# A change to a kernel

A Trainium2 kernel in Tile. Each change is traced through the code before it is run; then its result is given, and at the end why.

## The inputs

The reference program's inputs, by name, type and shape:

~~~text
x: float32 [1, 384, 192, 192]
L0_conv_w_qkv: float32 [1152, 384]
L0_conv_b_qkv: float32 [1152]
L0_conv_w_dw: float32 [1152, 1, 3, 3]
L0_conv_b_dw: float32 [1152]
L0_conv_w_proj: float32 [384, 384]
L0_conv_b_proj: float32 [384]
L0_conv_temperature: float32 [8, 1, 1]
L0_conv_a1: float32 [1]
L0_conv_a2: float32 [1]
L0_conv_a3: float32 [1]
L0_conv_a4: float32 [1]
L1_conv_w0: float32 [384, 1, 13, 13]
L1_conv_w1: float32 [384, 1, 5, 5]
L1_conv_w2: float32 [384, 1, 7, 7]
L1_conv_w3: float32 [384, 1, 5, 5]
L1_conv_w4: float32 [384, 1, 3, 3]
L1_conv_w5: float32 [384, 1, 3, 3]
L1_conv_w6: float32 [384, 1, 3, 3]
L1_conv_bn0: float32 [4, 384]
L1_conv_bn1: float32 [4, 384]
L1_conv_bn2: float32 [4, 384]
L1_conv_bn3: float32 [4, 384]
L1_conv_bn4: float32 [4, 384]
L1_conv_bn5: float32 [4, 384]
L1_conv_bn6: float32 [4, 384]
~~~

## The kernel

This version passes the check below. Parts that the changes do not touch are left out, as marked.

~~~python
from contextlib import ExitStack
import concourse.bass as bass
import concourse.tile as tile
from concourse import mybir
from concourse._compat import with_exitstack
F32 = mybir.dt.float32
AF = mybir.ActivationFunctionType
ALU = mybir.AluOpType
AX = mybir.AxisListType
PSUM = bass.MemoryType.PSUM
DRAM = bass.MemoryType.DRAM
P = 128
C = 384
NJ = C // P
H = W = 192
HW = H * W
HS = WS = 96
NG = 32
HEADS = 8
CH = C // HEADS
NPR = HEADS // 2
P2 = 2 * CH
KEEP = (CH // 2, CH * 2 // 3, CH * 3 // 4, CH * 4 // 5)
BRANCHES = ((5, 1), (7, 1), (5, 2), (3, 3), (3, 4), (3, 5))
K0 = 13
PAD = K0 // 2
NS = 112
UQ = 4
MR = H // UQ
BR, BC = 8, 16
NT, NBQ = H // BR, W // BC
NQ = MR + 3
NGR = 5
CC = 8
NE = 4
ME = MR // NE
TE = NT // NE
WP = W + 16
ZS = 24 * BC
NL = P2 // NJ
PLACES = [
# ... lines 42 to 46 left out
def tile_attn_then_large_kernel_conv(ctx: ExitStack, tc: tile.TileContext, a: dict, out: bass.AP):
    nc = tc.nc
    x = a["x"]
    const = ctx.enter_context(tc.tile_pool(name="const", bufs=1))
    dram = ctx.enter_context(tc.tile_pool(name="dram", bufs=1, space=DRAM))
    sums = dram.tile([C, HS * WS], F32, name="sums")
    pds = [dram.tile([2, P, HS // 2 * WS], F32, name=f"pd{j}") for j in range(NJ)]
    zds = [dram.tile([P, UQ * 32, ZS], F32, name=f"zd{j}") for j in range(NJ)]
    KX = BC - 1 + K0 + 32 - K0
    wfd = dram.tile([C, KX * K0], F32, name="wfd")
    ident = const.tile([P, P], F32, name="ident")
    CG = C // NG
    MORE = [-P * (j + 1) % CG for j in range(2)]
    gm = const.tile([P, NJ, NG], F32, name="gm")
    gmt = const.tile([NG, C + 2 * P], F32, name="gmt")
    shift = const.tile([P, NJ], F32, name="shift")
    def rsqrt(pool, v, eps, name):
        shape = list(v.shape)
        ve = pool.tile(shape, F32, name=f"{name}_ve")
        nc.vector.tensor_scalar(ve, v, eps, None, ALU.add)
        r = pool.tile(shape, F32, name=f"{name}_r")
# ... lines 68 to 70 left out
        t = pool.tile(shape, F32, name=f"{name}_t")
# ... lines 72 to 76 left out
    def group_stats(pool, psum, mv, name, gw, terms, outs, apart=False):
        ks = [k for k, _ in terms]
        own = slice(ks[0], ks[-1] + 1)
        nk = mv.shape[1]
        def mean_of(r):
            ps = psum.tile([NG, 1], F32, tag="gs", name=f"{name}_ps")
            for k in ks:
                nc.tensor.matmul(ps, lhsT=gw[k], rhs=r[:, k, 0:1], start=(k == ks[0]), stop=(k == ks[-1]))
            return ps
        ps = mean_of(mv)
        mean = pool.tile([NG, 1], F32, name=f"{name}_mean")
        yield
        nc.vector.tensor_copy(mean, ps)
        yield
        pb = psum.tile([P, nk, 1], F32, tag="gs", name=f"{name}_pb")
        for k, j in terms:
            nc.tensor.matmul(pb[:, k], lhsT=gmt[:, j * P : (j + 1) * P], rhs=mean, start=True, stop=True)
        s = pool.tile([P, nk, 1], F32, name=f"{name}_s")
        if apart:
            yield
        nc.vector.tensor_sub(s[:, own], mv[:, own, 0:1], pb[:, own])
        nc.vector.tensor_mul(s[:, own], s[:, own], s[:, own])
        nc.vector.tensor_add(s[:, own], s[:, own], mv[:, own, 1:2])
        yield
        if not apart:
            yield
        pv = mean_of(s)
        var = pool.tile([NG, 1], F32, name=f"{name}_var")
        if apart:
            yield
        nc.vector.tensor_copy(var, pv)
        r = yield from rsqrt(pool, var, 1e-5, name)
        sb = pool.tile([NG, 2], F32, name=f"{name}_sb")
        nc.vector.tensor_copy(sb[:, 0:1], r)
        nc.vector.scalar_tensor_tensor(sb[:, 1:2], mean, -1.0, r, ALU.mult, ALU.mult)
        yield
        if not apart:
            yield
        pc = psum.tile([P, NJ, 2], F32, tag="gs", name=f"{name}_pc")
        for j in outs:
            nc.tensor.matmul(pc[:, j], lhsT=gmt[:, j * P : (j + 1) * P], rhs=sb, start=True, stop=True)
        return pc
    def in_one(gen):
        while True:
            try:
                next(gen)
            except StopIteration as e:
                return e.value
    R = 4
    NB = HS // R
    SR = 2
    ctx_x = ExitStack()
    ax = ctx_x.enter_context(tc.tile_pool(name="ax", bufs=4, side="right"))
    xts = {}
    def load(B, sb):
        row0 = (B % NB * R + sb * SR) * 2
        xt = ax.tile([P, NJ, 2 * SR * W], F32, tag="xt", name=f"xt_{B}_{sb}")
        nc.sync.dma_start(
            out=xt,
            in_=x[:, row0 * W : (row0 + 2 * SR) * W].rearrange("(j p) n -> p j n", p=P),
        )
        xts[B, sb] = xt
    gn0 = const.tile([P, NJ, 2], F32, name="gn0")
    mv0 = const.tile([P, NJ, 2], F32, name="mv0")
    mvx = const.tile([P, 7, 2], F32, name="mvx")
    BY_ACT = (4, 7, 10, 13, 16, 19)
    PART = len(BY_ACT) * R / HS
    PARTS = (1 - PART, PART)
    terms = [(0, NJ), (1, 0), (2, 0), (3, NJ + 1), (4, 1), (5, 1), (6, 2)]
    ctx_v, ctx_a, ctx_qk = ExitStack(), ExitStack(), ExitStack()
    vpool = ctx_v.enter_context(tc.tile_pool(name="vpool", bufs=1))
    v = vpool.tile([P, NJ, HS, WS], F32, name="v")
    ssq = vpool.tile([P, 2 * NJ, NB], F32, name="ssq")
    bd = vpool.tile([P, NPR, P], F32, name="bd")
    aq = ctx_a.enter_context(tc.tile_pool(name="aq", bufs=1))
    NM = 3 * NJ
    nqk = 2 * NJ
    bq = aq.tile([P, NM], F32, name="bq")
    wd = aq.tile([P, NM, 9], F32, name="wd")
    bdw = aq.tile([P, NM], F32, name="bdw")
    wqk = aq.tile([P, NJ, 2 * C], F32, name="wqk")
    wqkv = a["wqkvT"].rearrange("(j p) o -> p j o", p=P)
    gps = ctx_a.enter_context(tc.tile_pool(name="gram", bufs=1, space=PSUM))
    gram = gps.tile([2 * CH, NPR, 2 * CH], F32, name="gram")
    qkvps = ctx_a.enter_context(tc.tile_pool(name="qkvps", bufs=2, space=PSUM))
    free = v.rearrange("p j h w -> p (j h w)")
    ZQ = 32 * NJ // NB
    FB = R * 2 * W
    HB = FB // 2
    NKEEP = 2
    EARLY = [(B, m) for B in range(6) for m in range(NJ)]
    LATE = 2
    o = 3 * ZQ * K0 * BC + 7 * BC
    kept = {}
    for j in range(2):
        for b in range(EARLY[-1][0] + 1 - NKEEP):
            kept[j, b] = free[:, o : o + FB]
            o += FB
    halves = [t[:, HB:] for t in kept.values()]
    begun = {}
    o_spare = o
    for key in EARLY:
        if halves and key[0] >= NKEEP:
            begun[key] = halves.pop(0)
        else:
            begun[key] = free[:, o : o + HB]
            o += HB
    spares = []
# ... lines 185 to 190 left out
    def halved(t):
        return t.rearrange("p (r w) -> p r w", r=SR)
    filled = []
    def fill(B, m, sb):
        if sb == 0 and (B, m) in begun:
            ps = qkvps.tile([P, SR, 512], F32, tag="qkv", name="qkv")
            nc.scalar.copy(ps[:, :, : 2 * W], halved(begun[B, m]))
            filled.append(ps)
    summed = set()
    def in_first(B, sb, j):
        return j < 2 if B < NKEEP else sb * NJ + j < 4
    def sum_up(t, xs, B, sb, j):
        xv = xs.rearrange("p (r y w x) -> p r y w x", r=SR, y=2, x=2)
        nc.gpsimd.tensor_add(t, xv[:, :, 0, :, 0], xv[:, :, 0, :, 1])
        nc.gpsimd.tensor_add(t, t, xv[:, :, 1, :, 0])
        nc.gpsimd.tensor_add(t, t, xv[:, :, 1, :, 1])
        o = (B % NB * R + sb * SR) * WS
        nc.gpsimd.dma_start(
            out=sums[j * P : (j + 1) * P, o : o + SR * WS], in_=t.rearrange("p r w -> p (r w)")
        )
        summed.add((B, sb, j))
    ctx_m = ExitStack()
    ctx_m.enter_context(tc.manual_schedule())
    with (
        tc.tile_pool(name="s1", bufs=1) as s1,
        tc.tile_pool(name="sx", bufs=1) as sx,
        tc.tile_pool(name="s_ps", bufs=2, space=PSUM) as s_ps,
    ):
        bn = s1.tile([P, NJ, 4, 7], F32, name="bn")
# ... lines 220 to 225 left out
        FX = NKEEP * FB
        NX = (HW - FX) // FB
        NS0 = 2 * 2 * 2
        ring += [sx.tile([P, FB], F32, name=f"xs{n}") for n in range(5)]
        stats = s1.tile([P, NJ, NS0 + NX * (FB // 512), 6], F32, name="stats")
        wf = s1.tile([P, NJ, KX, K0], F32, name="wf")
        nc.gpsimd.memset(wf, 0.0)
        wbs = []
        for i, (k, _) in enumerate(((K0, 1),) + BRANCHES):
            wb = s1.tile([P, NJ, k, k], F32, name=f"wb{i}")
            nc.gpsimd.dma_start(
                out=wb.rearrange("p j a b -> p j (a b)"), in_=a[f"w{i}"].rearrange("(j p) s -> p j s", p=P)
            )
            wbs.append(wb)
        xss, waiting = {}, list(range(NJ * NX))
        def load_blocks():
            while waiting:
                n = waiting[0]
                j, b = divmod(n, NX)
                if (j, b) in kept:
                    xs = kept[j, b]
                elif ring:
                    xs = ring.pop(0)
                else:
                    return
                eng = nc.scalar if n < 8 else nc.gpsimd if n % 2 == 1 else nc.sync
                eng.dma_start(out=xs, in_=x[j * P : (j + 1) * P, FX + b * FB : FX + (b + 1) * FB])
                xss[waiting.pop(0)] = xs
                if len(xss) == 2:
                    yield
        loading = load_blocks()
        next(loading)
        scale = in_one(rsqrt(s1, bn[:, :, 3, :], 1e-5, "bn"))
        nc.vector.tensor_mul(scale, scale, bn[:, :, 0, :])
        sh = s1.tile([P, NJ, 7], F32, name="sh")
        nc.vector.tensor_mul(sh, bn[:, :, 2, :], scale)
        nc.vector.tensor_sub(sh, bn[:, :, 1, :], sh)
        nc.vector.tensor_reduce(shift, sh, AX.X, ALU.add)
        assert next(loading, loading) is loading
        nc.gpsimd.dma_start(out=gm, in_=a["gm"].rearrange("(j p) g -> p j g", p=P))
        nc.gpsimd.dma_start(out=gmt[:, :C], in_=a["gmt"])
        nc.gpsimd.dma_start(out=ident, in_=a["ident"])
        nc.gpsimd.dma_start(out=bq[:, :nqk], in_=a["b_qkv"][:, :nqk])
        nc.gpsimd.dma_start(
            out=wd[:, :nqk], in_=a["w_dw"][: nqk * P].rearrange("(m p) t -> p m t", p=P)
        )
        nc.gpsimd.dma_start(out=bdw[:, :nqk], in_=a["b_dw"][:, :nqk])
        gwt = s1.tile([P, 2 * NJ - 2, NG], F32, name="gw")
        gw = []
        for j in range(2):
            e = stats[:, j].rearrange("p n s -> p (n s)")
            gw += [e[:, -3 * NG : -2 * NG], gwt[:, 2 * j], gwt[:, 2 * j + 1]]
        gw.append(gm[:, 2])
        def merge():
            c0 = BC - 1
            for j in range(NJ):
                nc.gpsimd.tensor_scalar(wf[:, j, c0 : c0 + K0, :], wbs[0][:, j], scale[:, j, 0:1], None, ALU.mult)
                yield
                for i, (k, r) in enumerate(BRANCHES):
                    o = PAD - r * (k - 1) // 2
                    n = r * (k - 1) + 1
                    zv = wf[:, j, c0 + o : c0 + o + n : r, o : o + n : r]
                    wb = wbs[i + 1][:, j]
                    nc.gpsimd.tensor_scalar(wb, wb, scale[:, j, i + 1 : i + 2], None, ALU.mult)
                    nc.gpsimd.tensor_add(zv, zv, wb)
                    yield
                if j > 0:
                    continue
                for jj in range(2):
                    g = P * (jj + 1) // CG
                    nc.gpsimd.memset(gw[3 * jj], 0.0)
                    nc.gpsimd.memset(gw[3 * jj][:, g : g + 1], MORE[jj] / P / CG)
                    for q, part in enumerate(PARTS):
                        nc.gpsimd.tensor_scalar(gw[3 * jj + 1 + q], gm[:, jj], part, None, ALU.mult)
                    yield
                    k = P * (jj + 1) - 1
                    nc.gpsimd.tensor_copy(
                        gmt[:, C + jj * P : C + (jj + 1) * P], gmt[:, k : k + 1].to_broadcast([NG, P])
                    )
                    yield
        merging = merge()
        def sum_one():
            if early_sums:
                t, B, sb, j = early_sums.pop(0)
                o = NJ * HS * WS - (len(early_sums) % 2 + 1) * SR * WS
                sum_up(free[:, o : o + SR * WS].rearrange("p (r w) -> p r w", r=SR), t, B, sb, j)
        def rows_stats(n):
            xt = xts[n // 2, n % 2]
            for j in range(NJ):
                nc.vector.bn_stats(stats[:, j, 2 * n, :], xt[:, j, :512])
                nc.vector.bn_stats(stats[:, j, 2 * n + 1, :], xt[:, j, 512:])
        def ready(B, sb, j):
            t = xts[B, sb][:, j] if B < NKEEP else kept[j, B - NKEEP][:, :HB]
            nc.scalar.activation(t, t, AF.Identity, bias=gn0[:, j, 1:2], scale=gn0[:, j, 0:1])
            early_sums.append((t, B, sb, j))
            pieces[B, sb, j] = t
        def multiply(B, m, js, ps=None):
            start = ps is None
            if start:
                ps = qkvps.tile([P, SR, 512], F32, tag="qkv", name="qkv")
            for r in range(SR):
                for j in js:
                    nc.tensor.matmul(
                        ps[:, r, : 2 * W],
                        lhsT=wqk[:, j, m * P : (m + 1) * P],
                        rhs=pieces[B, 0, j][:, r * 2 * W : (r + 1) * 2 * W],
                        start=(start and j == js[0]),
                        stop=(j == js[-1]),
                        skip_group_check=not start,
                    )
            return ps
        def put_by(B, m, ps):
            nc.scalar.copy(halved(begun[B, m]), ps[:, :, : 2 * W])
        def first_chunk():
            pc = yield from group_stats(s1, s_ps, mvx, "ga", gw, terms[:3], (0,), True)
            yield
            nc.vector.tensor_copy(gn0[:, 0], pc[:, 0])
            yield
            blocks = sorted({B for B, _ in EARLY if B >= NKEEP})
            ready(blocks[0], 0, 0)
            for B, m in EARLY:
                if B < NKEEP:
                    continue
                ps = multiply(B, m, (0,))
                if m == 0 and B + 1 in blocks:
                    ready(B + 1, 0, 0)
                if m > 0 and B - NKEEP < 2 * NKEEP // (NJ - 1) and m < NJ:
                    n = (B - NKEEP) * (NJ - 1) + m - 1
                    ready(n // 2, n % 2, 0)
                put_by(B, m, ps)
                yield
                yield
        def early():
            pc = yield from group_stats(s1, s_ps, mvx, "ge", gw, terms[1:6], (1,), True)
            yield
            nc.vector.tensor_copy(gn0[:, 1], pc[:, 1])
            ready(0, 0, 1)
            for n, (B, m) in enumerate(EARLY):
                if m == 0 and B < EARLY[-1][0]:
                    ready(B + 1, 0, 1)
                ps = multiply(B, m, (0, 1)) if B < NKEEP else multiply(B, m, (1,), filled.pop(0))
                if n + 1 == NKEEP * NJ:
                    fill(*EARLY[n + 1], 0)
                if n == len(EARLY) - 1:
                    yield True
                put_by(B, m, ps)
                if NKEEP * NJ - 1 <= n < len(EARLY) - 2:
                    fill(*EARLY[n + 2], 0)
                if n < NKEEP:
                    ready(n, 1, 1)
                if n >= len(EARLY) - LATE - 1:
                    yield True
        def normalize(B, sb, j):
            xt = xts[B, sb]
            nc.scalar.activation(xt[:, j], xt[:, j], AF.Identity, bias=gn0[:, j, 1:2], scale=gn0[:, j, 0:1])
        early_sums, pieces = [], {}
        begin, first = first_chunk(), early()
        going = False
        pivot = s1.tile([P, 2, 2], F32, name="pivot")
        acc = s1.tile([P, 2, len(BY_ACT), 2], F32, name="acc")
        done = [NS0] * NJ
        for n in range(NJ * NX):
            if n in (1, 3, 5, 7):
                rows_stats(n // 2)
            j, b = divmod(n, NX)
            xt = xss.pop(n)
            if j < 2 and b in BY_ACT:
                sums2 = acc[:, j, BY_ACT.index(b)]
                nc.scalar.activation(xt, xt, AF.Identity, bias=pivot[:, j, 0:1], accum_out=sums2[:, 0:1])
                nc.scalar.activation(xt, xt, AF.Square, accum_out=sums2[:, 1:2])
            else:
                for q in range(FB // 512):
                    nc.vector.bn_stats(stats[:, j, done[j], :], xt[:, q * 512 : (q + 1) * 512])
                    done[j] += 1
                    if j == 1:
                        next(begin, None)
                    if j == 2 and not going:
                        going = next(first)
                if j < 2 and b == 0:
                    nc.vector.bn_aggr(pivot[:, j], stats[:, j, NS0 : done[j]].rearrange("p n s -> p (n s)"))
                    nc.vector.tensor_scalar(pivot[:, j, 0:1], pivot[:, j, 0:1], -1.0, None, ALU.mult)
            if (j, b) not in kept:
                ring.append(xt)
            for _ in load_blocks():
                pass
            next(merging, None)
            if going and n % 2 == 1:
                sum_one()
            if j < 2 and b == NX - 16:
                w = P * (j + 1)
                nc.scalar.dma_start(
                    out=spares[j], in_=x[w : w + MORE[j], :].rearrange("c (k n) -> (c k) n", k=P // MORE[j])
                )
                nc.scalar.dma_start(out=wqk[:, j, :C], in_=wqkv[:, j, :C])
            if j < 2 and b == NX - 6:
                k = HW * MORE[j] // P // 384
                sy = stats[:, j, -k:]
                for q in range(k):
                    nc.vector.bn_stats(sy[:, q, :], spares[j][:, q * 384 : (q + 1) * 384])
                nc.vector.bn_aggr(mvx[:, 3 * j, :], sy.rearrange("p n s -> p (n s)"))
            if b == NX - 1:
                nc.vector.bn_aggr(
                    mvx[:, (1, 4, 6)[j], :], stats[:, j, : done[j]].rearrange("p n s -> p (n s)")
                )
                if j < 2:
                    m = mvx[:, 3 * j + 2, :]
                    nc.vector.tensor_reduce(m, acc[:, j].rearrange("p n s -> p s n"), AX.X, ALU.add)
                    nc.vector.tensor_scalar(m, m, 1.0 / len(BY_ACT) / FB, None, ALU.mult)
                    t = s1.tile([P, 1], F32, name=f"sq{j}")
                    nc.vector.tensor_mul(t, m[:, 0:1], m[:, 0:1])
                    nc.vector.tensor_sub(m[:, 1:2], m[:, 1:2], t)
                    nc.vector.tensor_sub(m[:, 0:1], m[:, 0:1], pivot[:, j, 0:1])
        nc.sync.dma_start(out=wqk[:, 2, :C], in_=wqkv[:, 2, :C])
        nc.sync.dma_start(out=wqk[:, :, C:], in_=wqkv[:, :, C : 2 * C])
        nc.sync.dma_start(
            out=wfd.rearrange("(j p) s -> p j s", p=P), in_=wf.rearrange("p j x y -> p j (x y)")
        )
        last = group_stats(s1, s_ps, mvx, "g0", gw, terms[4:], (2,))
        for _ in range(5):
            next(last)
        next(first)
        pc = in_one(last)
        nc.vector.tensor_copy(gn0[:, 2:], pc[:, 2:])
        normalize(0, 0, 2)
        next(first)
        fill(0, 0, 0)
        normalize(0, 1, 2)
        next(first)
        assert next(first, first) is first
    mv1 = const.tile([P, NJ, 2], F32, name="mv1")
    pre = const.tile([P, NJ, 2], F32, name="pre")
    bpj = const.tile([P, NJ], F32, name="bpj")
    quarter = const.tile([P, NJ], F32, name="quarter")
    ctx_l1 = ExitStack()
    with ctx_v:
        NEG = -(2.0**127)
        a2 = ctx_a.enter_context(tc.tile_pool(name="a2", bufs=1))
        aw = ctx_a.enter_context(tc.tile_pool(name="aw", bufs=1))
        a1 = ctx_qk.enter_context(tc.tile_pool(name="a1", bufs=1))
        trps = ctx_qk.enter_context(tc.tile_pool(name="trps", bufs=2, space=PSUM))
        jps = ctx_qk.enter_context(tc.tile_pool(name="jps", bufs=1, space=PSUM))
        wv = a2.tile([P, NJ, C], F32, name="wv")
        def load_v(c):
            m = nqk + c
            for q, n, ch in PLACES[c]:
                nc.sync.dma_start(out=wv[:, :, c * P + q : c * P + q + n], in_=wqkv[:, :, 2 * C + ch : 2 * C + ch + n])
                mm, p = divmod(2 * C + ch, P)
                nc.sync.dma_start(out=bq[q : q + n, m : m + 1], in_=a["b_qkv"][p : p + n, mm : mm + 1])
                nc.sync.dma_start(out=bdw[q : q + n, m : m + 1], in_=a["b_dw"][p : p + n, mm : mm + 1])
                nc.sync.dma_start(out=wd[q : q + n, m, :], in_=a["w_dw"][2 * C + ch : 2 * C + ch + n, :])
        gap = free[:, 3 * ZQ * K0 * BC : 3 * ZQ * K0 * BC + 7 * BC]
        nc.gpsimd.memset(gap, 0.0)
        def clear(n):
            j, n = divmod(n, 2 * UQ)
            u, below = divmod(n, 2)
            o, k = ((4 + u + K0) * BC, 7 - u) if below else (0, 4 + u)
            zd = zds[j]
            nc.gpsimd.dma_start(
                out=bass.AP(
                    zd.tensor, zd.offset + u * 32 * ZS + o, [[UQ * 32 * ZS, P], [ZS, 32], [1, k * BC]]
                ),
                in_=gap[:, : k * BC].unsqueeze(1).to_broadcast([P, 32, k * BC]),
            )
        pool_t = []
        for m in range(NM):
            pt = (a1 if m < 2 * NJ else a2).tile([P, R + 2, WS + 2], F32, name=f"pooled{m}")
# ... lines 492 to 495 left out
        def rows(b):
            k0 = 1 if b == 0 else 0
            return k0, R - k0, R - k0 + (1 if b == NB - 1 else 0)
        accs = {}
        def normalize(B, sb, j):
            if B < NKEEP and j < 2 or B == 0:
                return
            xt = xts[B, sb]
            nc.scalar.activation(xt[:, j], xt[:, j], AF.Identity, bias=gn0[:, j, 1:2], scale=gn0[:, j, 0:1])
        def add_up(B, sb, j):
            if in_first(B % NB, sb, j) == (B < NB) and (B, sb, j) not in summed:
                t = aw.tile([P, SR, WS], F32, tag="sum", name="sum", bufs=2)
                sum_up(t, xts[B, sb][:, j], B, sb, j)
        def project(B, m, sb):
# ... lines 510 to 512 left out
            else:
                ps = qkvps.tile([P, SR, 512], F32, tag="qkv", name="qkv")
# ... lines 515 to 527 left out
        def pool(m, sb, ps):
            mx = aw.tile([P, SR, WS], F32, tag="mx", name="mx", bufs=2)
            nc.vector.tensor_reduce(
                mx,
                ps[:, :, : 2 * W].rearrange("p r (y w x) -> p r w y x", y=2, x=2),
                AX.XY,
                ALU.max,
            )
            k = 2 + sb * SR
            nc.scalar.activation(
                pool_t[m][:, k : k + SR, 1 : 1 + WS], mx, AF.Identity, bias=bq[:, m : m + 1]
            )
        def begin(b, m):
# ... lines 541 to 544 left out
            else:
                acc = a1.tile([P, R + 1, WS], F32, name=f"acc_{b}_{m}", tag="acc", bufs=8)
# ... lines 547 to 568 left out
        def end(b, m):
            if m < 2 * NJ:
                na = rows(b)[2]
                junk = jps.tile([P, R + 1, WS], F32, name=f"junk_{b}_{m}", tag="junk")
                nc.scalar.activation(
                    junk[:, :na], accs[b, m][:, :na], AF.Square, accum_out=ssq[:, m, b : b + 1]
                )
            if b < NB - 1:
                pt = pool_t[m]
                nc.scalar.copy(pt[:, 0:2, 1 : 1 + WS], pt[:, R : R + 2, 1 : 1 + WS])
        def turn(b, i):
            n = min(P, rows(b)[2] * WS - i * P)
            qk = []
            for s in range(2):
                ps = trps.tile([P, C], F32, tag="tr", name="tr")
                for j in range(NJ):
                    acc = accs[b, s * NJ + j].rearrange("p r w -> p (r w)")
                    nc.tensor.transpose(ps[:n, j * P : (j + 1) * P], acc[:, i * P : i * P + n], ident)
                t = a1.tile([P, C], F32, tag=f"qk{s}", name=f"qk{s}")
                nc.scalar.copy(t[:n], ps[:n])
                qk.append(t)
            return qk, n, (b, i) == (0, 0), (b, i) == (NB - 1, chunks(NB - 1) - 1)
        def chunks(b):
            return -(-rows(b)[2] * WS // P)
        def add_gram(qk, n, first, last):
            for pr in range(NPR):
                cols = slice(pr * 2 * CH, (pr + 1) * 2 * CH)
                nc.tensor.matmul(
                    gram[:, pr, :],
                    lhsT=qk[0][:n, cols],
                    rhs=qk[1][:n, cols],
                    start=(first and pr == 0),
                    stop=(last and pr == NPR - 1),
                    skip_group_check=True,
                )
# ... lines 604 to 629 left out
        def attend(c1, c_ps):
            half = c1.tile([P2, 2], F32, name="half")
            nc.sync.dma_start(out=half, in_=a["half"])
            shid = c1.tile([P, 3 * P], F32, name="shid")
            nc.sync.dma_start(out=shid, in_=a["shid"])
            temp = c1.tile([P2, NPR], F32, name="temp")
# ... lines 636 to 641 left out
            gain = c1.tile([P2, len(KEEP)], F32, name="gain")
# ... lines 643 to 645 left out
            wide = c1.tile([P2, NPR, P], F32, name="wide")
            nc.gpsimd.memset(wide, 0.0)
            nc.gpsimd.memset(bd, 0.0)
            some = [c1.tile([P2, NPR, 8], F32, name=f"some{n}") for n in range(2)]
# ... lines 650 to 652 left out
            ss = c1.tile([P, 2 * NJ], F32, name="ss")
# ... lines 654 to 656 left out
            rn = c1.tile([P, 2 * NJ], F32, name="rn")
# ... lines 658 to 660 left out
            t = c1.tile([P, 2 * NJ], F32, name="rnt")
# ... lines 662 to 667 left out
            rb = c1.tile([P, NJ, P2], F32, name="rb")
# ... lines 669 to 671 left out
            rkp = c_ps.tile([P2, C], F32, name="rkp", tag="att")
            for j in range(NJ):
                nc.tensor.matmul(rkp[:, j * P : (j + 1) * P], lhsT=rb[:, j], rhs=ident, start=True, stop=True)
            rqp = c_ps.tile([P2, NPR], F32, name="rqp", tag="att")
# ... lines 676 to 686 left out
            rk = c1.tile([P2, NPR, P2], F32, name="rk")
            nc.scalar.copy(rk.rearrange("p a b -> p (a b)"), rkp)
            yield
            rqt = c1.tile([P2, NPR], F32, name="rqt")
            nc.vector.tensor_copy(rqt, rqp)
            gs = c1.tile([P2, NPR, P2], F32, name="gs")
            nc.vector.tensor_mul(gs, gram, rk)
            yield
            s = c1.tile([P2, NPR, CH], F32, name="s")
# ... lines 696 to 702 left out
            mx = c1.tile([P2, NPR], F32, name="mxs")
            nc.vector.tensor_reduce(mx, s, AX.X, ALU.max)
            e = c1.tile([P2, NPR, CH], F32, name="e")
# ... lines 706 to 708 left out
            at = c1.tile([P2, NPR, CH], F32, name="at")
            def soft(i, left):
                me = c1.tile([P2, NPR, CH], F32, name=f"me{i}")
                nc.vector.scalar_tensor_tensor(me, left, NEG, e, ALU.is_equal, ALU.mult)
                zs = c1.tile([P2, NPR], F32, name=f"zs{i}")
# ... lines 714 to 725 left out
            top = c1.tile([P2, NPR, 8], F32, name="top")
            for i, kk in enumerate(KEEP):
                while taken < kk:
                    n = min(8, kk - taken)
                    rest = c1.tile([P2, NPR, CH], F32, name=f"left{i}_{taken}")
# ... lines 731 to 738 left out
                    left, taken = rest, taken + n
                yield from soft(i, left)
            def places(pr):
                if pr == NJ:
                    return [(0, P2, 0)]
                return [(q, n, ch - pr * P2) for q, n, ch in PLACES[pr][:-1]]
            for pr in range(NPR):
                for q, n, o in places(pr):
                    for h in range(2):
                        lo, hi = max(o, h * CH), min(o + n, (h + 1) * CH)
                        if lo < hi:
                            nc.vector.tensor_scalar(
                                wide[:, pr, q + lo - o : q + hi - o],
                                at[:, pr, lo - h * CH : hi - h * CH],
                                half[:, h : h + 1],
                                None,
                                ALU.mult,
                            )
                yield
            yield
            for pr in range(NPR):
                bp = c_ps.tile([P, P2], F32, name=f"bdp{pr}", tag="att")
                k = P if pr < NJ else P2
                nc.tensor.matmul(bp[:k], lhsT=wide[:, pr, :k], rhs=ident[:P2, :P2], start=True, stop=True)
                yield
                for q, n, o in places(pr):
                    nc.scalar.copy(bd[:k, pr, q : q + n], bp[:k, o : o + n])
                yield
        late = {}
        def at(step, f, *args):
            late.setdefault(step, []).append((f, args))
        turned = []
        def turn_next(b, i):
            turned.append(turn(b, i))
        def gram_next():
            add_gram(*turned.pop(0))
        attention = []
        def begin_attention():
            ctx_qk.close()
            c1 = ctx_qk.enter_context(tc.tile_pool(name="c1", bufs=1))
            c_ps = ctx_qk.enter_context(tc.tile_pool(name="c_ps", bufs=2, space=PSUM))
            attention.append(attend(c1, c_ps))
        turns = [m + s * NJ for m in range(NJ) for s in range(2)] + [2 * NJ + m for m in range(NJ)]
        steps = [
            (B, u, turns[(2 * NJ if B >= NB else 0) + u // 2], u % 2)
            for B in range(2 * NB)
            for u in range(2 * NJ if B >= NB else 4 * NJ)
        ]
        with ctx_m:
            for sb in range(2):
                for j in range(NJ):
                    normalize(0, sb, j)
                    add_up(0, sb, j)
            for s, (B, u, m, sb) in enumerate(steps):
                b = B % NB
                if u == 0 and 1 <= B < 2 * NB - 1:
                    for i in range(2):
                        load(B + 1, i)
                for f, args in late.pop(s, ()):
                    f(*args)
                if attention:
                    next(attention[0], None)
                ps = project(B, m, sb)
                if s + 1 < len(steps):
                    n = steps[s + 1]
                    fill(n[0], n[2], n[3])
                pool(m, sb, ps)
                if B < NB and u == 4:
                    clear(b)
                if B < NB and u == 8:
                    strip(b)
                if 8 <= s < 8 + NJ:
                    load_v(s - 8)
                if B + 1 < 2 * NB:
                    ahead = (u - 6,) if B < NB else (2 * u - 6, 2 * u - 5)
                    for n in ahead:
                        if 0 <= n < 2 * NJ:
                            normalize(B + 1, *divmod(n, NJ))
                            at(s + 1, add_up, B + 1, *divmod(n, NJ))
                if sb == 1:
                    at(s + 1, begin, b, m)
                    for h in range(2):
                        at(s + 2 + h, taps, b, m, h)
                    at(s + 4, end, b, m)
                    if m == 2 * NJ - 1:
                        for i in range(chunks(b)):
                            at(s + 4 + i, turn_next, b, i)
                            at(s + 5 + i, gram_next)
                        if b == NB - 1:
# ... lines 828 to 835 left out
        RB = 4
        NBK = RB * WS
        NBB = HS // RB
        b2 = ctx_v.enter_context(tc.tile_pool(name="b2", bufs=1))
        wp = b2.tile([P, NJ, C], F32, name="wp")
        stats_s = b2.tile([P, NJ, NBB, 6], F32, name="stats_s")
        smj = {}
        def load_sum(n):
            i, b = divmod(n, NBB)
            smj[n] = b2.tile([P, NBK], F32, tag="smj", name=f"smj_{n}", bufs=5)
            nc.sync.dma_start(out=smj[n], in_=sums[i * P : (i + 1) * P, b * NBK : (b + 1) * NBK])
        with (
            tc.tile_pool(name="bx", bufs=3) as bx,
            tc.tile_pool(name="bg", bufs=3) as bg,
            tc.tile_pool(name="b1", bufs=1) as b1,
            tc.tile_pool(name="b1_ps", bufs=2, space=PSUM) as b1_ps,
        ):
            nc.sync.dma_start(out=bpj, in_=a["b_proj"])
            def load_sums(b):
                sm = bx.tile([P, NJ - 1, NBK], F32, tag="sm", name=f"sm_{b}")
                nc.sync.dma_start(
                    out=sm, in_=sums[P:, b * NBK : (b + 1) * NBK].rearrange("(j p) n -> p j n", p=P)
                )
                return sm
            def sum_stats(b):
                sm = sms.pop(0)
                for j in range(1, NJ):
                    nc.vector.bn_stats(stats_s[:, j, b, :], sm[:, j - 1])
            heads = [slice(NL * c, NL * c + NL) for c in range(NJ)]
            def of_block(c, b):
                return v[:, c, b * RB : (b + 1) * RB, :].rearrange("p r w -> p (r w)")
            def gather(b):
                hx = b1.tile([P2, NBK], F32, tag="hx", name=f"hx_{b}", bufs=3)
                for c, p in enumerate(heads):
                    nc.gpsimd.tensor_copy(hx[p], of_block(c, b)[p])
                return hx
            with tc.manual_schedule():
                t = b1.tile([P, NJ], F32, name="t")
                nc.vector.reciprocal(t, gn0[:, :, 0])
                nc.vector.tensor_scalar(quarter, t, 0.25, None, ALU.mult)
                nc.vector.tensor_mul(t, t, gn0[:, :, 1])
                nc.vector.tensor_sub(pre[:, :, 0], bpj, t)
                nc.vector.memset(mv1, 1.0)
                d = b1.tile([P, 2, 1], F32, name="d")
                nc.vector.tensor_sub(d, mvx[:, 1:5:3, 0:1], mvx[:, 2:6:3, 0:1])
                nc.vector.tensor_mul(d, d, d)
                nc.vector.tensor_scalar(d, d, PART * (1 - PART), None, ALU.mult)
                for q, part in enumerate(PARTS):
                    nc.vector.scalar_tensor_tensor(d, mvx[:, q + 1 : q + 5 : 3, 1:2], part, d, ALU.mult, ALU.add)
                nc.vector.tensor_copy(mv0[:, :2, 1:2], d)
                nc.vector.tensor_copy(mv0[:, 2, 1:2], mvx[:, 6, 1:2])
                hxs = [gather(b) for b in range(2)]
                sms = [load_sums(b) for b in range(2)]
                for c in range(NJ):
                    for q, n, ch in PLACES[c]:
                        nc.sync.dma_start(out=wp[q : q + n, c, :], in_=a["wprojT"][ch : ch + n, :])
                for b in range(NBB):
                    if b + 2 < NBB:
                        hxs.append(gather(b + 2))
                    if b >= 2:
                        sum_stats(b - 2)
                        sms.append(load_sums(b))
                    pss = []
                    for c in range(NPR):
                        k = P if c < NJ else P2
                        ps = b1_ps.tile([P, NBK], F32, tag=f"av{c}", name="av")
                        nc.tensor.matmul(
                            ps[:k],
                            lhsT=bd[:k, c, :k],
                            rhs=of_block(c, b) if c < NJ else hxs.pop(0),
                            start=True,
                            stop=True,
                        )
                        pss.append(ps)
                    for c in range(NJ):
                        nc.scalar.activation(of_block(c, b), pss[c], AF.Gelu)
                    g = bg.tile([P2, NBK], F32, tag="gx", name=f"gx_{b}")
                    nc.scalar.activation(g, pss[NJ][:P2], AF.Gelu)
                    for c, p in enumerate(heads):
                        if c == 0:
                            nc.scalar.copy(of_block(c, b)[p], g[p])
                        else:
                            nc.vector.tensor_copy(of_block(c, b)[p], g[p])
                for b in range(NBB - 2, NBB):
# ... lines 920 to 922 left out
        NK = C // CC
        KK = P // CC
        l1 = ctx_l1.enter_context(tc.tile_pool(name="l1", bufs=1, side="right"))
        l1a = ctx_l1.enter_context(tc.tile_pool(name="l1a", bufs=1, side="right"))
        d1 = ctx_l1.enter_context(tc.tile_pool(name="d1", bufs=1, side="right"))
        d_ps = ctx_l1.enter_context(tc.tile_pool(name="d_ps", bufs=1, space=PSUM))
        l_ps = ctx_l1.enter_context(tc.tile_pool(name="l_ps", bufs=4, space=PSUM))
        par = l1.tile([P, KK, NJ, 2], F32, name="par")
        edge = l1.tile([P, 2, KK, NJ, 2], F32, name="edge")
        cb = l1.tile([P, C], F32, name="cb")
        xn, xp = [], []
        def patches(pool, i):
            t = pool.tile([P, ME + 1, WP], F32, name=f"xn{i}")
            nc.gpsimd.memset(t[:, :, :PAD], 0.0)
            nc.gpsimd.memset(t[:, :, PAD + W :], 0.0)
            xn.append(t)
            t = pool.tile([P, CC, NQ, NBQ], F32, name=f"xp{i}")
            xp.append(t)
        def xn_of(k):
            return xn[max(0, k - 1) % 2]
        patches(l1, 0)
        mask = l1.tile([P, UQ, BC], F32, name="mask")
        nc.vector.tensor_copy(mask, ident.rearrange("p (u c) -> p u c", u=UQ)[:, :, PAD : PAD + BC])
        sdb = l1.tile([P, C], F32, name="sdb")
        inside = d1.tile([P, 2], F32, name="inside")
# ... lines 948 to 952 left out
        of = d1.tile([P, KK], F32, name="of")
        nc.vector.tensor_reduce(of, idv, AX.X, ALU.add)
        nth = d1.tile([P, CC], F32, name="nth")
        nc.vector.tensor_reduce(nth, ident.rearrange("p (k c) -> p c k", c=CC), AX.X, ALU.add)
        spread = d1.tile([P, UQ, CC, NE], F32, name="spread")
# ... lines 958 to 960 left out
        def derive(i, stats):
            mvs = d1.tile([P, 2], F32, name="mvs", tag="mvs")
            nc.vector.bn_aggr(mvs, stats_s[:, i].rearrange("p n s -> p (n s)"))
            t = d1.tile([P, 1], F32, name="t", tag="t")
# ... lines 965 to 967 left out
            mvt = d1.tile([P, 2], F32, name="mvt", tag="mvt")
# ... lines 969 to 979 left out
            chp = d1.tile([P, nj, 2], F32, name="chp", tag="chp")
            nc.vector.tensor_copy(chp, pc[:, own])
            sd = d1.tile([P, nj], F32, name="sd", tag="sd")
            nc.vector.reciprocal(sd, chp[:, :, 0])
            mean = d1.tile([P, nj], F32, name="mean", tag="mean")
# ... lines 985 to 987 left out
            dd = d1.tile([P, KK, nj * 2], F32, name="dd", tag="dd")
# ... lines 989 to 993 left out
            sv = d1.tile([P, 2, nj, P], F32, name="sv", tag="sv")
# ... lines 995 to 998 left out
            pp = d_ps.tile([P, KK, nj * 2], F32, tag="gs", name=f"pp{i}")
# ... lines 1000 to 1007 left out
            ps = d_ps.tile([P, 2, nj, P], F32, tag="gs", name=f"shp{i}")
# ... lines 1009 to 1023 left out
        def rotate(kind, k, turn, shape, n):
            pool, bufs = (l1a, 1) if turn % n == 0 else (pools["more"], n - 1)
            return pool.tile(shape, F32, tag=kind, name=f"{kind}_{k}", bufs=bufs)
# ... lines 1027 to 1061 left out
        def load_taps(k, eng=nc.sync, n=CC):
            wt = taps[k] = rotate("wt", k, k, [P, CC, ZS], 3)
            j, kk = divmod(k, KK)
            for c in range(0, CC, n):
                c0 = kk * CC + c
                eng.dma_start(out=wt[:, c : c + n], in_=zds[j][c0 : c0 + n].rearrange("c p z -> p c z"))
                yield
        def patch(k, lo=0, hi=CC):
            for c in range(lo, hi):
                cc = k * CC + c
                w = taps[k][:, c, 10 * BC : 14 * BC]
                nc.vector.scalar_tensor_tensor(
                    w, mask.rearrange("p u x -> p (u x)"), sdb[:, cc : cc + 1], w, ALU.mult, ALU.add
                )
        def residual(k, eng=nc.gpsimd, n=ME + 1):
            for m0 in range(0, ME + 1, n):
                m1 = min(m0 + n, ME + 1)
                rv = raws[k][:, m0:m1].rearrange("p m (w x) -> p (m w) x", x=2)
                uv = ups[k][:, m0:m1].rearrange("p m w -> p (m w)")
                eng.tensor_add(rv, rv, uv.unsqueeze(2).to_broadcast([P, (m1 - m0) * WS, 2]))
                yield
        def normalize1(k, i):
            j, kk = divmod(k, KK)
            raw, t = raws[k], xn_of(k)
            m0, m1, pr = ((1, ME, par), (0, 1, edge[:, 0]), (ME, ME + 1, edge[:, 1]))[i]
            nc.scalar.activation(
                t[:, m0:m1, PAD : PAD + W],
                raw[:, m0:m1],
                AF.Identity,
                bias=pr[:, kk, j, 1:2],
                scale=pr[:, kk, j, 0:1],
            )
# ... lines 1094 to 1107 left out
        def convolve(k, c, co):
            wt, d = taps[k], xp[k % 2]
            ps = l_ps.tile([P, NT, NBQ], F32, tag="conv", name="conv")
# ... lines 1111 to 1122 left out
        def finish(k, co, lo, n=TE, engines=(nc.gpsimd,)):
            o = lo.tile([P, TE, 2, W], F32, tag="o", name=f"o_{k}")
# ... lines 1125 to 1143 left out
        def all_of(gen):
            for _ in gen:
                pass
        running = []
        def advance():
            for g in list(running):
                if next(g, running) is running:
                    running.remove(g)
        with (
            tc.tile_pool(name="by", bufs=3) as by,
            tc.tile_pool(name="b2_ps", bufs=3, space=PSUM) as b2_ps,
        ):
            stats1 = l1.tile([P, NJ, NBB, 6], F32, name="stats_t")
            with tc.manual_schedule():
                for n in range(NJ * NBB):
# ... lines 1159 to 1164 left out
                    ps = b2_ps.tile([P, NBK], F32, tag="pj", name="pj")
# ... lines 1166 to 1173 left out
                    pj = by.tile([P, 2, RB // 2, WS], F32, tag="pjs", name="pjs", bufs=6)
# ... lines 1175 to 1180 left out
                    t = by.tile([P, NBK], F32, tag="cell", name="cell", bufs=1)
# ... lines 1182 to 1223 left out
    with (
        tc.tile_pool(name="l2", bufs=1) as l2,
        tc.tile_pool(name="more", bufs=1) as more,
        tc.tile_pool(name="lo", bufs=2) as lo,
    ):
        pools["more"] = more
        with tc.manual_schedule():
# ... lines 1231 to 1234 left out
            for k in range(NK):
# ... lines 1236 to 1240 left out
                co = lo.tile([P, CC, NT, NBQ], F32, tag="co", name=f"co_{k}")
# ... lines 1242 to 1260 left out
def kernel(**inputs):
# ... lines 1262 to 1264 left out
    def get(name):
        return np.asarray(inputs[name])
# ... lines 1267 to 1294 left out
    for name, v in arrays.items():
        aps[name] = nc.dram_tensor(f"in_{name}", v.shape, mybir.dt.from_np(v.dtype), kind="ExternalInput").ap()
    out = nc.dram_tensor("out_0", (C, H, W), F32, kind="ExternalOutput").ap()
# ... lines 1298 to 1302 left out
~~~

## The check

Each version is built for the chip and then run in the instruction-level simulator with its race detector on. The run must end, and the outputs must be finite and agree with the reference within bounds. A version can fail by a data race, a semaphore race, a deadlock, NaN or inf, wrong values, a read of memory that it has not written, or a refusal by the build. The simulator fills memory that was never written with NaN and refuses most reads of bytes that still belong to an earlier tile. Tile gives a tile its slot at its first write; tiles of one tag take their slots in the order in which the code first writes them, while other ready work may be reordered; a deadlock over slots is found when the kernel is built. The race detector takes semaphore waits and drains, with what follows from them, as order. Queue order serves between TensorE's matmuls and transposes, except in the row-tile case below; on another engine it does not order a compute instruction's write after an earlier compute instruction's read, whatever the distance. It also counts as data races, when nothing orders them, two engines on one PSUM bank and 32-partition quadrant, reads included; two matmuls from different row tiles of one tiling mode into one bank and quadrant; and two Pool instructions in which different Q7 cores both read or both write the same 16 partitions, the cores being counted from each operand's start partition. A wait on an engine's compute instruction covers its earlier compute instructions. Most reads of SBUF or PSUM bytes last written under another tensor's name are refused, padding included.

## Change 1, to the kernel above

~~~diff
--- before.py
+++ after.py
@@ -138,11 +138,11 @@
         xts[B, sb] = xt
     gn0 = const.tile([P, NJ, 2], F32, name="gn0")
     mv0 = const.tile([P, NJ, 2], F32, name="mv0")
-    mvx = const.tile([P, 7, 2], F32, name="mvx")
-    BY_ACT = (4, 7, 10, 13, 16, 19)
-    PART = len(BY_ACT) * R / HS
-    PARTS = (1 - PART, PART)
-    terms = [(0, NJ), (1, 0), (2, 0), (3, NJ + 1), (4, 1), (5, 1), (6, 2)]
+    mvx = const.tile([P, 11, 2], F32, name="mvx")
+    OF = (0, 4, 7)
+    BY_ACT = ((4, 7, 10, 13, 16, 19),) * 2 + ((1, 7),)
+    PARTS = [(1 - (len(bs) + 1) * R / HS, R / HS, len(bs) * R / HS) for bs in BY_ACT]
+    terms = [(OF[j] + q, j if q else NJ + j) for j in range(NJ) for q in range(j // 2, 4)]
     ctx_v, ctx_a, ctx_qk = ExitStack(), ExitStack(), ExitStack()
     vpool = ctx_v.enter_context(tc.tile_pool(name="vpool", bufs=1))
     v = vpool.tile([P, NJ, HS, WS], F32, name="v")
@@ -270,12 +270,15 @@
             out=wd[:, :nqk], in_=a["w_dw"][: nqk * P].rearrange("(m p) t -> p m t", p=P)
         )
         nc.gpsimd.dma_start(out=bdw[:, :nqk], in_=a["b_dw"][:, :nqk])
-        gwt = s1.tile([P, 2 * NJ - 2, NG], F32, name="gw")
-        gw = []
-        for j in range(2):
+        gwt = s1.tile([P, 2, NG], F32, name="gw")
+        e = bn.rearrange("p j q i -> p (j q i)")
+        gw = [gwt[:, 0], gwt[:, 1], e[:, :NG], e[:, NG : 2 * NG]]
+        for j in range(NJ):
             e = stats[:, j].rearrange("p n s -> p (n s)")
-            gw += [e[:, -3 * NG : -2 * NG], gwt[:, 2 * j], gwt[:, 2 * j + 1]]
-        gw.append(gm[:, 2])
+            gw += [e[:, -36 - n * NG : -36 - (n - 1) * NG] for n in (1, 2)] if j < 2 else [e[:, -NG:]]
+        o = NJ * HS * WS - 2 * SR * WS
+        gw += [free[:, o - n * NG : o - (n - 1) * NG] for n in (1, 2)]
+        gw = dict(zip((k for k, _ in terms), gw))
         def merge():
             c0 = BC - 1
             for j in range(NJ):
@@ -291,13 +294,13 @@
                     yield
                 if j > 0:
                     continue
+                for k, jj in terms:
+                    if jj < NJ:
+                        nc.gpsimd.tensor_scalar(gw[k], gm[:, jj], PARTS[jj][k - OF[jj] - 1], None, ALU.mult)
                 for jj in range(2):
                     g = P * (jj + 1) // CG
-                    nc.gpsimd.memset(gw[3 * jj], 0.0)
-                    nc.gpsimd.memset(gw[3 * jj][:, g : g + 1], MORE[jj] / P / CG)
-                    for q, part in enumerate(PARTS):
-                        nc.gpsimd.tensor_scalar(gw[3 * jj + 1 + q], gm[:, jj], part, None, ALU.mult)
-                    yield
+                    nc.gpsimd.memset(gw[OF[jj]], 0.0)
+                    nc.gpsimd.memset(gw[OF[jj]][:, g : g + 1], MORE[jj] / P / CG)
                     k = P * (jj + 1) - 1
                     nc.gpsimd.tensor_copy(
                         gmt[:, C + jj * P : C + (jj + 1) * P], gmt[:, k : k + 1].to_broadcast([NG, P])
@@ -337,7 +340,7 @@
         def put_by(B, m, ps):
             nc.scalar.copy(halved(begun[B, m]), ps[:, :, : 2 * W])
         def first_chunk():
-            pc = yield from group_stats(s1, s_ps, mvx, "ga", gw, terms[:3], (0,), True)
+            pc = yield from group_stats(s1, s_ps, mvx, "ga", gw, terms[:4], (0,), True)
             yield
             nc.vector.tensor_copy(gn0[:, 0], pc[:, 0])
             yield
@@ -356,7 +359,7 @@
                 yield
                 yield
         def early():
-            pc = yield from group_stats(s1, s_ps, mvx, "ge", gw, terms[1:6], (1,), True)
+            pc = yield from group_stats(s1, s_ps, mvx, "ge", gw, terms[1:8], (1,), True)
             yield
             nc.vector.tensor_copy(gn0[:, 1], pc[:, 1])
             ready(0, 0, 1)
@@ -381,16 +384,29 @@
         early_sums, pieces = [], {}
         begin, first = first_chunk(), early()
         going = False
-        pivot = s1.tile([P, 2, 2], F32, name="pivot")
-        acc = s1.tile([P, 2, len(BY_ACT), 2], F32, name="acc")
+        pivot = s1.tile([P, NJ, 2], F32, name="pivot")
+        acc = s1.tile([P, NJ, len(BY_ACT[0]), 2], F32, name="acc")
+        def aggregate(j, q, n0, n1):
+            nc.vector.bn_aggr(mvx[:, OF[j] + q], stats[:, j, n0:n1].rearrange("p n s -> p (n s)"))
         done = [NS0] * NJ
         for n in range(NJ * NX):
             if n in (1, 3, 5, 7):
                 rows_stats(n // 2)
             j, b = divmod(n, NX)
             xt = xss.pop(n)
-            if j < 2 and b in BY_ACT:
-                sums2 = acc[:, j, BY_ACT.index(b)]
+            if b == NX - 1:
+                n0 = done[j]
+                aggregate(j, 1, 0, n0)
+                na = len(BY_ACT[j])
+                m = mvx[:, OF[j] + 3, :]
+                nc.vector.tensor_reduce(m, acc[:, j, :na].rearrange("p n s -> p s n"), AX.X, ALU.add)
+                nc.vector.tensor_scalar(m, m, 1.0 / na / FB, None, ALU.mult)
+                t = s1.tile([P, 1], F32, name="sq")
+                nc.vector.tensor_mul(t, m[:, 0:1], m[:, 0:1])
+                nc.vector.tensor_sub(m[:, 1:2], m[:, 1:2], t)
+                nc.vector.tensor_sub(m[:, 0:1], m[:, 0:1], pivot[:, j, 0:1])
+            if b in BY_ACT[j]:
+                sums2 = acc[:, j, BY_ACT[j].index(b)]
                 nc.scalar.activation(xt, xt, AF.Identity, bias=pivot[:, j, 0:1], accum_out=sums2[:, 0:1])
                 nc.scalar.activation(xt, xt, AF.Square, accum_out=sums2[:, 1:2])
             else:
@@ -401,7 +417,7 @@
                         next(begin, None)
                     if j == 2 and not going:
                         going = next(first)
-                if j < 2 and b == 0:
+                if b == 0:
                     nc.vector.bn_aggr(pivot[:, j], stats[:, j, NS0 : done[j]].rearrange("p n s -> p (n s)"))
                     nc.vector.tensor_scalar(pivot[:, j, 0:1], pivot[:, j, 0:1], -1.0, None, ALU.mult)
             if (j, b) not in kept:
@@ -422,25 +438,15 @@
                 sy = stats[:, j, -k:]
                 for q in range(k):
                     nc.vector.bn_stats(sy[:, q, :], spares[j][:, q * 384 : (q + 1) * 384])
-                nc.vector.bn_aggr(mvx[:, 3 * j, :], sy.rearrange("p n s -> p (n s)"))
+                nc.vector.bn_aggr(mvx[:, OF[j], :], sy.rearrange("p n s -> p (n s)"))
             if b == NX - 1:
-                nc.vector.bn_aggr(
-                    mvx[:, (1, 4, 6)[j], :], stats[:, j, : done[j]].rearrange("p n s -> p (n s)")
-                )
-                if j < 2:
-                    m = mvx[:, 3 * j + 2, :]
-                    nc.vector.tensor_reduce(m, acc[:, j].rearrange("p n s -> p s n"), AX.X, ALU.add)
-                    nc.vector.tensor_scalar(m, m, 1.0 / len(BY_ACT) / FB, None, ALU.mult)
-                    t = s1.tile([P, 1], F32, name=f"sq{j}")
-                    nc.vector.tensor_mul(t, m[:, 0:1], m[:, 0:1])
-                    nc.vector.tensor_sub(m[:, 1:2], m[:, 1:2], t)
-                    nc.vector.tensor_sub(m[:, 0:1], m[:, 0:1], pivot[:, j, 0:1])
+                aggregate(j, 2, n0, done[j])
         nc.sync.dma_start(out=wqk[:, 2, :C], in_=wqkv[:, 2, :C])
         nc.sync.dma_start(out=wqk[:, :, C:], in_=wqkv[:, :, C : 2 * C])
         nc.sync.dma_start(
             out=wfd.rearrange("(j p) s -> p j s", p=P), in_=wf.rearrange("p j x y -> p j (x y)")
         )
-        last = group_stats(s1, s_ps, mvx, "g0", gw, terms[4:], (2,))
+        last = group_stats(s1, s_ps, mvx, "g0", gw, terms[5:], (2,))
         for _ in range(5):
             next(last)
         next(first)
@@ -452,6 +458,7 @@
         normalize(0, 1, 2)
         next(first)
         assert next(first, first) is first
+        assert next(begin, begin) is begin
     mv1 = const.tile([P, NJ, 2], F32, name="mv1")
     pre = const.tile([P, NJ, 2], F32, name="pre")
     bpj = const.tile([P, NJ], F32, name="bpj")
@@ -772,6 +779,27 @@
             turned.append(turn(b, i))
         def gram_next():
             add_gram(*turned.pop(0))
+        def input_variance():
+            d = aw.tile([P, NJ, 2], F32, name="d")
+            d2 = aw.tile([P, NJ, 2], F32, name="d2")
+            e = aw.tile([P, NJ, 1], F32, name="e")
+            for js in (slice(0, 2), slice(2, NJ)):
+                p, n = PARTS[js.start], js.stop - js.start
+                mv = mvx[:, OF[js.start] :][:, : 4 * n].rearrange("p (j q) s -> p j q s", q=4)
+                yield nc.vector.tensor_sub(d[:, js], mv[:, :, 2:4, 0], mv[:, :, 1:2, 0].to_broadcast([P, n, 2]))
+                yield nc.vector.tensor_mul(d2[:, js], d[:, js], d[:, js])
+                var = mv0[:, js, 1:2]
+                yield nc.vector.tensor_scalar(e[:, js], d[:, js, 0:1], p[1], None, ALU.mult)
+                yield nc.vector.scalar_tensor_tensor(
+                    e[:, js], d[:, js, 1:2], p[2], e[:, js], ALU.mult, ALU.add
+                )
+                yield nc.vector.tensor_mul(e[:, js], e[:, js], e[:, js])
+                yield nc.vector.scalar_tensor_tensor(
+                    var, mv[:, :, 1:2, 1], p[0], e[:, js], ALU.mult, ALU.subtract
+                )
+                for q in range(2):
+                    for t in (mv[:, :, 2 + q : 3 + q, 1], d2[:, js, q : q + 1]):
+                        yield nc.vector.scalar_tensor_tensor(var, t, p[1 + q], var, ALU.mult, ALU.add)
         attention = []
         def begin_attention():
             ctx_qk.close()
@@ -785,6 +813,9 @@
             for u in range(2 * NJ if B >= NB else 4 * NJ)
         ]
         with ctx_m:
+            variance = input_variance()
+            for s in range(2 * 10):
+                at(len(steps) // 4 + s, next, variance, None)
             for sb in range(2):
                 for j in range(NJ):
                     normalize(0, sb, j)
@@ -876,14 +907,6 @@
                 nc.vector.tensor_mul(t, t, gn0[:, :, 1])
                 nc.vector.tensor_sub(pre[:, :, 0], bpj, t)
                 nc.vector.memset(mv1, 1.0)
-                d = b1.tile([P, 2, 1], F32, name="d")
-                nc.vector.tensor_sub(d, mvx[:, 1:5:3, 0:1], mvx[:, 2:6:3, 0:1])
-                nc.vector.tensor_mul(d, d, d)
-                nc.vector.tensor_scalar(d, d, PART * (1 - PART), None, ALU.mult)
-                for q, part in enumerate(PARTS):
-                    nc.vector.scalar_tensor_tensor(d, mvx[:, q + 1 : q + 5 : 3, 1:2], part, d, ALU.mult, ALU.add)
-                nc.vector.tensor_copy(mv0[:, :2, 1:2], d)
-                nc.vector.tensor_copy(mv0[:, 2, 1:2], mvx[:, 6, 1:2])
                 hxs = [gather(b) for b in range(2)]
                 sms = [load_sums(b) for b in range(2)]
                 for c in range(NJ):
~~~

### Trace

1. Hunks in order.
 - Constants: `mvx` grows from 7 to 11 entries. `OF`, a per-chunk `BY_ACT`, three-way `PARTS` and `terms` are redefined.
 - `gw`: 11 weight blocks of 32 floats, now in `gwt`, `bn`, the `stats` tails and `free`.
 - `merge`: writes them, with fewer yields.
 - `first_chunk` and `early`: new slices of `terms`.
 - Loop: `pivot` and `acc` cover three chunks, chunk 2 gets ScalarE blocks 1 and 7, the last block gets its own aggregate, and tile `sq` is reused.
 - `last` takes `terms[5:]`, and `begin` is asserted to be finished.
 - `input_variance` is added: `aw` tiles `d`, `d2`, `e`, spread over 20 late steps writing `mv0`. The old variance code in `b1` goes.

2. Index arithmetic. HW=36864, FB=1536, FX=3072, so NX=22, and NS0=8. `terms` gives (0,3),(1,0),(2,0),(3,0); (4,4),(5,1),(6,1),(7,1); (8,2),(9,2),(10,2). That is 11 entries with k=0..10, matching `mvx`. The `gw` list has 4+2+2+1+2=11 blocks, so the zip drops nothing. Slices: `terms[:4]` is k 0..3, `terms[1:8]` is k 1..7, `terms[5:]` is k 5..10. Each is contiguous, so `own` covers only columns that `pb` and `s` have had written.

3. Do the weights in `stats` collide with statistics? Each chunk has 74 entries, 444 floats. Chunks 0 and 1 use 8+16·3=56 entries, floats 0..335. The weights lie at 376..407 and 344..375. MORE is 4 and 8, so k is 3 and 6, and the `sy` region is at most the last 36 floats, 408..443. The pieces touch without overlapping. Chunk 2 uses 8+20·3=68 entries, floats 0..407, and its weights begin at 412. All disjoint.

4. Do the weights in `bn` destroy a value still needed? `bn` has 84 floats and k=2,3 take the first 64. The printed readers are `rsqrt`, the two multiplies and `tensor_sub(sh, bn[:, :, 1, :], sh)`, all issued before `merging` is created. The VectorE read and the later GpSimd write share bytes of this tile, so Tile orders them. The written block is full width (`tensor_scalar(gw[k], gm[:, jj], ...)`), and TensorE reads it under the same name.

5. Do the `free` weights collide? o=27648−384=27264, giving 27232..27263 and 27200..27231. `sum_one` uses 27264 upward. `kept` starts at 2608 and takes 8·1536, to 14896; `begun` adds 6·768 and then 4·768, to 22576. `spares` and the initial `ring` are set in lines left out; if three more ring blocks follow, they end at 27184. The printed lines show no overlap, and the omitted ones cannot be settled here. Later writes of `v` carry the same tensor name and come after the reads by `last`.

6. Are the weights written before the first read? Chunk 0 in `merge` yields 7 times, so call 8 (n=7) writes every k with jj<3, the memsets for jj=0 and its `gmt` copy; call 9 does jj=1. The first reader is `begin`, at j=1, n=22. The part index `k - OF[jj] - 1` runs 0..2 (k=8 gives 8−7−1=0). k=0 and k=4 come from the memsets alone: `gw[OF[jj]]` is `gwt[:, 0]` and a chunk 0 tail. `merge` has 23 yields, and 66 calls exhaust it before the `wfd` store.

7. Are the fractions right? Blocks per chunk are 24. Chunks 0 and 1: main is 2 row blocks plus 15, 17/24; last 1/24; ScalarE 6/24. Chunk 2: main 2+19=21/24, last 1/24, ScalarE 2/24. `PARTS` gives exactly these in (main, last, act) order, and `mvx` slots OF+1, OF+2, OF+3 are filled in that order.

8. Loop trips. n=0: `pivot` is formed from entries 8..10 and negated. n=44 (j=2, b=0) does the same, so block 1 on ScalarE has its bias. Blocks 1 and 7 of chunk 2 are not in `kept` (j<2 only), so overwriting them in place loses nothing. At b=21, `n0` is 53 for chunk 0 and 65 for chunk 2. Entries 0..n0−1 are all written, `rows_stats` having finished at n=7. Only `acc[:, j, :na]` is read, and those columns are written, since all ScalarE blocks lie before 21. Variance is taken before the pivot is added back. Block 21 then adds three entries, and `aggregate(j, 2, n0, done[j])` reads those.

9. Could the reused `sq` tile block? One slot serves three tiles. The earlier tile's last reader is a VectorE `tensor_sub` 22 blocks earlier in program order, so each release precedes the next write and no cycle exists.

10. Generators. `begin` advances in chunk 1's bn_stats loop, 48 times as before. Its printed yields are 6 in `group_stats`, 2 around the copy and 24 in the block loop, 32 plus those of `rsqrt` (partly left out). Fewer than 16 there satisfies the new assert. `early` loses six possible calls of 66 in chunk 2, but reaches its `True` after roughly a dozen. A delayed `going` may pop fewer `early_sums`.

11. PSUM. Tag `gs` has two slots; `begin`, `early` and `last` use theirs in sequence and `early` is past its `pc` when `last` starts. The `pb` tile is 11 floats, within one bank. Each `pb` matmul overwrites its own column, and the Trainium skill states that the start flag clears bits, not data, so columns keep their results.

12. `input_variance`. Per slice there are 6 + 4 = 10 yields, 20 in all, matching `range(2 * 10)`. `steps` has 288+144=432 items, so steps 108..127, all reached. For chunk 2, `mvx[:, 7:][:, :4]` makes q=1..3 entries 8, 9, 10. Shapes are [P,n,2] for `d` and [P,n,1] for the rest. The formula is p0·v0 − (Σp·d)² + Σp·v + Σp·d², the exact pooled variance. `d`, `d2`, `e` are written before being read. Operands are fp32 SBUF starting at partition 0, so VectorE's different-quadrant hazard does not arise; the Trainium skill warns that a same-engine read-after-write needs a semaphore, which Tile supplies for these tracked tiles.

13. Removed block: it wrote only `mv0` variances from `mvx`. The new code writes all three into the same `const` tile long before `derive`. The three `d` tiles and larger `mvx` add about a hundred bytes; `s1` loses 256 in `gwt` and gains less. A total cannot be formed.

14. Weighing. No printed line gives a failure. The riskiest new access is the weights in `free` at 27200..27263, bounded above by `sum_one` at 27264 and below by the printed regions ending at 22576; the omitted ring and spare lines leave a small doubt, as do the `rsqrt` yield count and SBUF room. The forecast is that the version passes.

Verdict before the run: it passes the check (chance of passing: 86 in 100).

### Result

The version passed the check. It also gave the right result on a Trainium2 chip.

## Why change 1 passed

A near version read memory that it had not written, or went out of bounds:

~~~text
RuntimeError: Attempt to read data for sbuf tensor mvx_77 (id: 12) accessed memory that's partially uninitialized
~~~

From that version to this one (the hunks that bear on the fault; 6 others are left out):

~~~diff
--- before.py
+++ after.py
@@ -139,8 +139,9 @@
     gn0 = const.tile([P, NJ, 2], F32, name="gn0")
     mv0 = const.tile([P, NJ, 2], F32, name="mv0")
-    mvx = const.tile([P, 4 * NJ, 2], F32, name="mvx")
+    mvx = const.tile([P, 11, 2], F32, name="mvx")
+    OF = (0, 4, 7)
     BY_ACT = ((4, 7, 10, 13, 16, 19),) * 2 + ((1, 7),)
     PARTS = [(1 - (len(bs) + 1) * R / HS, R / HS, len(bs) * R / HS) for bs in BY_ACT]
-    terms = [(4 * j + q, j if q else NJ + j) for j in range(NJ) for q in range(j // 2, 4)]
+    terms = [(OF[j] + q, j if q else NJ + j) for j in range(NJ) for q in range(j // 2, 4)]
     ctx_v, ctx_a, ctx_qk = ExitStack(), ExitStack(), ExitStack()
     vpool = ctx_v.enter_context(tc.tile_pool(name="vpool", bufs=1))
@@ -387,5 +388,5 @@
         acc = s1.tile([P, NJ, len(BY_ACT[0]), 2], F32, name="acc")
         def aggregate(j, q, n0, n1):
-            nc.vector.bn_aggr(mvx[:, 4 * j + q], stats[:, j, n0:n1].rearrange("p n s -> p (n s)"))
+            nc.vector.bn_aggr(mvx[:, OF[j] + q], stats[:, j, n0:n1].rearrange("p n s -> p (n s)"))
         done = [NS0] * NJ
         for n in range(NJ * NX):
~~~

The easiest place to break was `own = slice(ks[0], ks[-1] + 1)` in `group_stats`. It turns a list of entries into one span, and `mv[:, own, 0:1]` then reads every column in the span, listed or not. Chunk 2 has no part 0, because `range(j // 2, 4)` starts at 1 there.

The near version numbered entries `4 * j + q` in a `4 * NJ` wide `mvx`. Its list was 0..7, 9, 10, 11. No printed line writes entry 8: `aggregate` fills parts 1 and 2, `m` fills part 3, and the `sy` write runs only for `j < 2`. The final call, `terms[5:]`, spans 5..11 and so includes 8. The message names `mvx_77` as partially uninitialized. The likely reader is `tensor_sub(s[:, own], mv[:, own, 0:1], pb[:, own])`, as the message names no instruction.

Here `OF = (0, 4, 7)` packs chunk 2 into 8..10. The slices are 0..3, 1..7 and 5..10, without gaps, and every entry has a writer. `aggregate` and `m` use the same `OF[j]`. The rule that a read of unwritten bytes is refused comes from the check and the message.

The trace in hindsight. The forecast was right. Step 2 decided it: it listed the eleven entries and closed `own` as contiguous. Step 7 added that parts 1 to 3 are filled in `mvx`, and step 6 named the sources of the weights. The closing step ranked the `free` weights as riskiest, while the near version's run broke in the `own` span, which step 2 had closed. One detail is false: step 12 gives [P,n,1] to everything except `d`, while `d2[:, js]` is [P,n,2] too. The operand shapes still match, so nothing turned on it. Step 5 rested on a guess about ring blocks in left-out lines, and step 10 on the `rsqrt` yield count; step 13 formed no space total. The pass settles the ring placement, the `begin` assert and the SBUF room for this version.

To carry over. When a change renumbers entries of a packed statistics tile, check each slice built from the first and last index: every column inside it needs a writer, including an index that a chunk skips.
